# A change to a kernel

A Trainium2 kernel in raw Bass. Each change is traced through the code before it is run; then its result is given, and at the end why.

## The inputs

The reference program's inputs, by name, type and shape:

~~~text
x: float32 [64, 64, 128]
ctx_1024: float32 [64, 64, 128]
mask_BxS2_bk0: bool [64, 64]
L0_attn_params: float32 [16, 36]
L0_attn_Wv: float32 [128, 128]
L0_attn_bv: float32 [128]
L0_attn_Wo: float32 [128, 128]
L0_attn_bo: float32 [128]
L0_xattn_W_Q: float32 [128, 1024]
L0_xattn_W_K: float32 [128, 1024]
L0_xattn_W_V: float32 [128, 1024]
L0_xattn_W_O: float32 [1024, 128]
L0_ffn_Wqkv: float32 [6, 128, 3072]
L0_ffn_q_scale: float32 [6, 64]
L0_ffn_k_scale: float32 [6, 64]
L0_ffn_Wo: float32 [6, 1024, 128]
L0_ffn_ln_g: float32 [6, 128]
L0_ffn_ln_b: float32 [6, 128]
L0_ffn_W1: float32 [6, 128, 682]
L0_ffn_b1: float32 [6, 682]
L0_ffn_W2: float32 [6, 341, 128]
L0_ffn_b2: float32 [6, 128]
~~~

## The kernel

This version passes the check below. Parts that the changes do not touch are left out, as marked.

~~~python
import numpy as np
from contextlib import ExitStack
import concourse.bass as bass
from concourse import mybir
FP32, BF16, I32, U8 = mybir.dt.float32, mybir.dt.bfloat16, mybir.dt.int32, mybir.dt.uint8
ALU = mybir.AluOpType
ACT = mybir.ActivationFunctionType
AX = mybir.AxisListType
BATCH, SEQ, DIM = 64, 64, 128
TILES = BATCH * SEQ // 128
HEADS, PAIRS = 16, 8
HD = 64
SD = DIM // HEADS
DEPTH, WINDOW = 6, 32
INNER = HEADS * HD
FF = int(DIM * 4 * 2 / 3)
FF_CHUNKS = [(c * 128, min(128, FF - c * 128)) for c in range(3)]
# ... lines 18 to 22 left out
def at_least(eng, sem, value):
    if not isinstance(value, int) or value > 0:
        eng.wait_ge(sem, value)
# ... lines 26 to 29 left out
def flat(ap):
    return ap.rearrange("p a b -> p (a b)")
def build(nc, x, ctx_in, mask, params, wvT, bv, woT_a, bo, wq, wk, wv, wo_x, wqkv, q_scale, k_scale, wo,
          ln_gT, ln_bT, w1, b1T, w2, b2, c_ident, c_shift, c_causal, c_rot, c_heads8, out):
    es = ExitStack()
    with es:
        def sb(name, shape, dt=FP32):
            return es.enter_context(nc.sbuf_tensor(name, shape, dt))
        def sem(name):
            return es.enter_context(nc.semaphore(name))
# ... lines 40 to 42 left out
        m.wqkv, m.q_scale, m.k_scale, m.wo, m.ln_gT, m.ln_bT = wqkv, q_scale, k_scale, wo, ln_gT, ln_bT
        m.w1, m.b1T, m.w2, m.b2, m.c_ident, m.c_shift = w1, b1T, w2, b2, c_ident, c_shift
        m.c_causal, m.c_rot, m.c_heads8, m.out = c_causal, c_rot, c_heads8, out
# ... lines 46 to 51 stand in the diff
        m.W2 = sb("W2", [128, 2, 3 * DIM])
        m.ident = sb("ident", [128, 128])
# ... lines 54 to 60 stand in the diff
        m.b1col = sb("b1col", [128, 2, 3, DEPTH])
        m.ones = sb("ones", [1, 128])
# ... lines 63 to 77 left out
        m.mask8 = sb("mask8", [128, BATCH * SEQ // 4], I32)
        m.maskb = sb("maskb", [128, BATCH * SEQ], BF16)
        m.ctx_sb = sb("ctx_sb", [128, 4, DIM])
# ... lines 81 to 100 stand in the diff
        m.OT = sb("OT", [128, 2, 1024])
        m.ys = sb("ys", [128, 2, DIM])
# ... lines 103 to 112 left out
        m.psum = es.enter_context(nc.psum_tensor("bank", [128, 4096], FP32))
        m.bank = [m.psum[:, n * 512:(n + 1) * 512] for n in range(8)]
        m.self_V = flat(m.sq[:, :, :])[:, 0:576].rearrange("p (t b c n) -> p t b c n", t=4, b=2, n=SD + 1)
        m.self_xm = m.OT[:, :, 0:512].rearrange("p t (b n) -> p t b n", b=2)
# ... lines 117 to 130 stand in the diff
        cross_attention(nc, sem, m)
        local(nc, sem, m)
# ... lines 133 to 153 left out
def late_loads(m):
    loads = [
        (m.causal, m.c_causal), (m.rot[:, :, :, :], m.c_rot), (m.gcol[:, :], m.ln_gT), (m.bcol[:, :], m.ln_bT),
        (m.mask8[:, :], m.mask.to_broadcast([128, BATCH * SEQ // 4])),
    ]
    for side in range(2):
# ... lines 160 to 171 stand in the diff
    made, turned, copied = sem("setup_made"), sem("setup_turned"), sem("setup_copied")
    x_tiles = m.x.rearrange("(t b) s d -> (b s) t d", b=2)
    first = [(m.ident[:, :], m.c_ident), (m.heads8[:, :], m.c_heads8), (m.wvT_sb[:, :], m.wvT), (m.woT_sb[:, :], m.woT_a),
             (m.bvcol[:, :], m.bv.rearrange("o p -> p o")), (m.borow[:, :], m.bo)]
    @m.sync.append
    def _(sp):
        sp.dma_start(m.X[:, 0:8, :], x_tiles[:, 0:8, :]).then_inc(m.x_in[0], 16)
        sp.wait_ge(zeroed, 1)
        for i in range(SD):
            off = i * (i + 1) // 2
            sp.dma_start(m.tril[i:128:SD, 0:i + 1], m.params[:, off:off + i + 1],
                         allow_slow_non_contiguous=True).then_inc(tril_in, 16)
    @m.gpsimd.append
    def _(pool):
# ... lines 186 to 188 left out
        pool.memset(m.spare[:, :], 0.0)
        pool.memset(m.H[:, :, :, :], 1.0)
# ... lines 191 to 197 stand in the diff
        dve.wait_ge(tril_in, 16 * SD)
        dve.tensor_tensor(m.trilbd[:, :].rearrange("p (h j) -> p h j", j=SD),
                          m.tril[:, :].unsqueeze(1).to_broadcast([128, HEADS, SD]),
                          m.heads8[:, :].unsqueeze(2).to_broadcast([128, HEADS, SD]), ALU.mult).then_inc(made, 1)
        dve.tensor_reduce(m.head_in4[:, :], m.heads8[:, :].rearrange("p (g j) -> p j g", j=4), AX.X, ALU.add)
        dve.wait_ge(turned, 2)
# ... lines 204 to 212 left out
    def _(act):
        for dst, src in first:
            act.dma_start(dst, src, allow_slow_non_contiguous=True).then_inc(early, 16)
        act.wait_ge(turned, 1)
        act.activation(m.trilT[:, :], m.bank[0][:, 0:128], ACT.Copy).then_inc(copied, 1)
        act.wait_ge(turned, 3)
# ... lines 219 to 224 stand in the diff
    sp.dma_start(m.WO[:, par, :].rearrange("p (c n) -> p c n", n=DIM),
                 m.wo[l, :, :].rearrange("(c p) n -> p c n", p=128)).then_inc(m.w_out, 16)
def load_first_ff(sp, m, l):
    sp.dma_start(m.W1[:, :], m.w1[l, :, :]).then_inc(m.w_1, 16)
def load_second_ff(sp, m, l, par):
    at, rows = FF_CHUNKS[2]
# ... lines 231 to 234 left out
def self_attention(nc, sem, m):
    N = TILES
    b = m.bank
    V_BANK, OUT, TURNED_IN, SCORE_SIDE, O_TURNED = b[6], b[7], b[5], b[7], b[6]
    PT_BANK = (b[4], b[5])
# ... lines 240 to 247 left out
    s.scores, s.mx, s.less, s.probs = sem("self_scores"), sem("self_mx"), sem("self_less"), sem("self_probs")
    s.p_turned, s.p_copied = sem("self_p_turned"), sem("self_p_copied")
    s.o, s.inverse, s.normal = sem("self_o"), sem("self_inverse"), sem("self_normal")
    s.o_turned, s.o_copied, s.wo, s.y1 = sem("self_o_turned"), sem("self_o_copied"), sem("self_wo"), sem("self_y1")
    s.stats, s.var, s.vare, s.pow = sem("self_stats"), sem("self_var"), sem("self_vare"), sem("self_pow")
    s.rstd, s.xn = sem("self_rstd"), sem("self_xn")
    def exists(t):
        return 0 <= t < N
    @m.sync.append
    def _(sp):
# ... lines 258 to 260 left out
        for dst, src in m.late_loads:
            sp.dma_start(dst, src).then_inc(m.late_in, 16)
        for dst, w in ((m.WA[:, 1, 0:INNER], m.wq), (m.WA[:, 1, INNER:2 * INNER], m.wk), (m.cross_wv, m.wv)):
            sp.dma_start(dst, w).then_inc(m.cross_w, 16)
# ... lines 265 to 267 left out
            load_input_weights(sp, m, 0, 0, c)
        load_value_weights(sp, m, 0)
# ... lines 270 to 275 stand in the diff
        def turned(dst, src):
            return nc.tensor.transpose(dst, src, m.ident[:, :])
        def head_outputs(t):
            if exists(t):
                pe.wait_ge(s.p_copied, 2 * t + 2)
                pe.wait_ge(s.v_copied, t + 1)
                for c in range(PAIRS):
                    for e, bb in ((0, 0), (1, 1), (0, 1), (1, 0)):
                        rows, q = slice(64 * e, 64 * e + 64), slice(64 * bb, 64 * bb + 64)
                        at = c * 128 + bb * 64
                        last = mm(o_all[q, e, c, :], m.PT[rows, t % 2, at:at + 64], m.self_V[rows, t % 4, bb, c, :],
# ... lines 287 to 289 left out
        def scores(t):
            if exists(t):
# ... lines 292 to 294 left out
                for bb in range(2):
                    for g in range(4):
                        rows = slice(32 * g, 32 * g + 32)
                        last = mm(b[g][64 * bb:64 * bb + 64, 0:256], m.self_tT[rows, t % 2, bb * 64:bb * 64 + 64],
# ... lines 299 to 352 left out
        def copy(dst, src):
            return nc.scalar.activation(dst, src, ACT.Copy)
# ... lines 355 to 401 left out
    def _(dve):
        tt = nc.vector.tensor_tensor
# ... lines 404 to 431 left out
        def less_maximum(t):
            if exists(t):
# ... lines 434 to 437 left out
                tt(m.P[:, t % 2, :].rearrange("p (g j k) -> p g j k", j=4, k=SEQ), s_all,
                   mx.unsqueeze(3).to_broadcast([128, 4, 4, SEQ]), ALU.subtract).then_inc(s.less, 1)
        def constants_made(i):
# ... lines 441 to 444 left out
            elif 1 <= i < 5:
# ... lines 446 to 457 stand in the diff
            added(i - 4)
            outputs_normal(i - 3)
            less_maximum(i - 1)
    @m.gpsimd.append
    def _(pool):
        tt = nc.gpsimd.tensor_tensor
# ... lines 464 to 495 left out
def cross_attention(nc, sem, m):
    N = TILES
    b = m.bank
    S_BANK, QT_BANK, KT_BANK = (b[0], b[3]), (b[1], b[2]), (b[0], b[3])
    V_BANK, PT_BANK, PV_BANK = (b[5], b[1]), (b[6], b[7]), (b[2], b[4])
    OUT, TURNED_IN = b[7], b[4]
    WQ, WK, WV, WO = m.WA[:, 1, 0:INNER], m.WA[:, 1, INNER:2 * INNER], m.cross_wv, m.WO[:, 1, :]
# ... lines 503 to 507 left out
    s.q, s.q_copied, s.k, s.k_copied = pair("q"), pair("q_copied"), pair("k"), pair("k_copied")
    s.v, s.v_copied = pair("v"), pair("v_copied")
    s.scores, s.mx, s.less, s.probs = sem("cross_scores"), pair("mx"), pair("less"), pair("probs")
    s.row_sum, s.inverse, s.normal = pair("row_sum"), pair("inverse"), pair("normal")
    s.p_turned, s.p_copied = pair("p_turned"), pair("p_copied")
# ... lines 513 to 518 stand in the diff
    @m.sync.append
    def _(sp):
        ctx_tiles = m.ctx_in.rearrange("(t b) s d -> t (b s) d", b=2)
        for t in range(N):
# ... lines 523 to 525 left out
    def _(pe):
        mm = nc.tensor.matmul
        def turned(dst, src):
            return nc.tensor.transpose(dst, src, m.ident[:, :])
# ... lines 530 to 535 left out
        def out_projection(t):
            if exists(t):
                pe.wait_ge(s.o_copied[0], t + 1)
                pe.wait_ge(s.o_copied[1], t + 1)
                for c in range(PAIRS):
                    at = (c % 2) * 512 + c // 2 * 128
                    last = mm(OUT[:, 0:128], m.OT[:, t % 2, at:at + 128], WO[:, c * 128:(c + 1) * 128],
                              start=(c == 0), stop=(c == PAIRS - 1))
                last.then_inc(s.wo, 1)
        def queries(t, j):
            if exists(t):
                pe.wait_ge(s.x_copied, t + 1)
                if t == 0:
                    pe.wait_ge(m.cross_w, 64)
                if j == 0:
                    at_least(pe, s.v_copied[1], t)
                for n in range(4):
                    at = j * 512 + n * 128
                    last = mm(QT_BANK[j][:, n * 128:(n + 1) * 128], WQ[:, at:at + 128], m.xsT[:, t % 2, :],
                              start=True, stop=True)
                last.then_inc(s.q[j], 1)
# ... lines 557 to 629 left out
    def _(act):
        def copy(dst, src):
            return nc.scalar.activation(dst, src, ACT.Copy)
# ... lines 633 to 636 left out
        def queries_out(t, j):
            if exists(t):
                act.wait_ge(s.q[j], t + 1)
                copy(m.qT[:, t % 2, j * 512:(j + 1) * 512], QT_BANK[j][:, :]).then_inc(s.q_copied[j], 1)
# ... lines 641 to 648 left out
        def exponents(t, a):
            if exists(t):
                act.wait_ge(s.less[a], t + 1)
                part = m.P[:, t % 2, a * 512:(a + 1) * 512]
# ... lines 653 to 667 left out
        for i in range(N + 3):
# ... lines 669 to 681 left out
            probs_out(i - 1, 1)
# ... lines 683 to 688 stand in the diff
        def by_head(ap):
            return ap.rearrange("p (n k) -> p n k", k=SEQ)
        def less_maximum(t, a):
            if exists(t):
                mx = m.mx[:, 8 * a:8 * a + 8]
                dve.wait_ge(s.scores, 2 * t + 2)
                nc.vector.tensor_reduce(mx, by_head(S_BANK[a][:, :]), AX.X, ALU.max).then_inc(s.mx[a], 1)
# ... lines 696 to 706 left out
        def added(t):
            if exists(t):
# ... lines 709 to 712 left out
                dve.wait_ge(s.y1, t + 1)
# ... lines 714 to 716 left out
        for i in range(N + 2):
            inverse_sums(i - 1, 1)
            inverse_sums(i - 1, 0)
# ... lines 720 to 725 stand in the diff
        def probs_scaled(t, a):
            if exists(t):
                pool.wait_ge(s.inverse[a], t + 1)
                part = m.P[:, t % 2, a * 512:(a + 1) * 512].rearrange("p (n k) -> p n k", k=SEQ)
                tt(part, part, m.inv_sum[:, t % 2, 8 * a:8 * a + 8].unsqueeze(2).to_broadcast([128, 8, SEQ]),
                   ALU.mult).then_inc(s.normal[a], 1)
        def inverse_deviation(t):
            if exists(t):
                one = slice(t % 2, t % 2 + 1)
                pool.wait_ge(s.var, t + 1)
                nc.gpsimd.tensor_scalar(m.vare[:, :], m.mv[:, t % 2, 1:2], EPS, None, ALU.add).then_inc(s.vare, 1)
                at_least(pool, s.xn, t - 1)
                pool.wait_ge(s.vare, t + 1)
                tt(m.rstd[:, one], m.vare[:, :], m.minus_half[:, :], ALU.pow).then_inc(s.pow, 1)
# ... lines 740 to 745 stand in the diff
            inverse_deviation(i - 2)
QUERIES, KEYS = 0, 1
STORED = 4
LAST = 8
class Counted:
    def __init__(self, sem, order):
        self.sem, self.order = sem, order
    def upto(self, part, tiles):
        return len(self.order) * (tiles - 1) + self.order.index(part) + 1 if tiles > 0 else 0
def local(nc, sem, m):
    N = TILES * DEPTH
# ... lines 757 to 763 stand in the diff
        return Counted(sem("local_" + name), order)
    four = ((QUERIES, 0), (QUERIES, 1), (KEYS, 0), (KEYS, 1))
    s = Names()
# ... lines 767 to 776 stand in the diff
    s.inverse, s.normal = counted("inverse", 1, 0), counted("normal", 1, 0)
    s.p_turned, s.p_moved = counted("p_turned", 1, 0), [sem("local_p_moved_even"), sem("local_p_moved_odd")]
    s.o, s.o_copied, s.wo, s.y1 = sem("local_o"), counted("o_copied", 1, 0), sem("local_wo"), sem("local_y1")
# ... lines 780 to 784 left out
    def exists(t):
        return 0 <= t < N
    def tile_of(buf, t):
        return buf[:, t % TILES, :]
    def layer(t):
        return t // TILES
# ... lines 791 to 850 left out
    def _(pe):
        mm = nc.tensor.matmul
        def turned(dst, src):
            return nc.tensor.transpose(dst, src, m.ident[:, :])
        def input_turned(t):
            if exists(t):
                pe.wait_ge(s.ystat[t % 2], 48 * (t // 2) + 48)
                at_least(pe, s.o_copied.sem, s.o_copied.upto(0, t - 4))
                turned(TURNED_IN[:, 0:128], m.ystat[:, t % 2, :]).then_inc(s.x_turned, 1)
        def ff_out(t):
# ... lines 861 to 913 stand in the diff
                    pe.wait_ge(m.w_v, 16 * layer(t) + 16)
                    at_least(pe, s.xn_copied, t - 5)
                    if t < 7:
                        pe.wait_ge(s.rotated.sem, s.rotated.upto((QUERIES, 1), t + 1))
                else:
                    at_least(pe, s.k_copied.sem, s.k_copied.upto(0, t))
                mm(V_BANK[j][:, :], m.xsT[:, t % 2, :], m.WV[:, j * 512:(j + 1) * 512], start=True, stop=True)\
# ... lines 921 to 928 stand in the diff
                crossed = ((0, 0), (1, 1), (0, 1), (1, 0))
                for a, bb in crossed:
                    half = slice(64 * a, 64 * a + 64)
                    mm(S_BANK[a][64 * bb:64 * bb + 64, :], m.identb[half, half], m.causalb[half, :],
                       start=True, stop=False)
# ... lines 934 to 940 stand in the diff
        def ff_in(t):
            if exists(t):
                pe.wait_ge(s.xn_copied, t + 1)
                pe.wait_ge(m.w_1, 16 * layer(t) + 16)
                pe.wait_ge(s.v_copied.sem, s.v_copied.upto(0, min(t + 8, N)))
# ... lines 946 to 948 left out
                for c, (at, rows) in enumerate(FF_CHUNKS):
                    for side, off in ((0, FF), (1, 0)):
                        last = mm(FF_BANK[c][0:rows, side * 128:(side + 1) * 128], m.W1[:, off + at:off + at + rows],
                                  m.xnT[:, t % 2, :], start=True, stop=True)
                    last.then_inc(s.ff, 1)
        def head_outputs(t):
            if exists(t):
# ... lines 956 to 960 left out
                for hp in range(PAIRS):
                    for bb, a in ((0, 0), (1, 1), (0, 1), (1, 0)):
                        rows, head, vals = slice(64 * bb, 64 * bb + 64), slice(64 * a, 64 * a + 64), (2 * hp + a) * 64
                        probs = m.Z[rows, t % 2, a, 0:3:2, hp * 32:hp * 32 + 32]
                        last = mm(PV_BANK[bb][head, hp * 64:hp * 64 + 64], m.V[rows, t % 4, vals:vals + 64], probs,
# ... lines 966 to 968 left out
        def out_projection(t):
            if exists(t):
# ... lines 971 to 973 left out
                for c in range(PAIRS):
                    last = mm(OUT[:, 0:128], m.OT[:, t % 2, c * 128:c * 128 + 128], wo[:, c * 128:(c + 1) * 128],
                              start=(c == 0), stop=(c == PAIRS - 1))
                last.then_inc(s.wo, 1)
        def normal_turned(t):
            if exists(t):
                pe.wait_ge(s.xn, t + 1)
                pe.wait_ge(s.rotated.sem, s.rotated.upto((QUERIES, 1), min(t + 7, N)))
                turned(TURNED_OUT[:, 0:128], m.xn[:, t % 2, :]).then_inc(s.xn_turned, 1)
        for i in range(N + LAST + 1):
            input_turned(i)
# ... lines 985 to 997 stand in the diff
            values(i, 0)
            scores(i - 1)
            ff_in(i - 7)
    @m.scalar.append
    def _(act):
        def copy(dst, src):
            return nc.scalar.activation(dst, src, ACT.Copy)
# ... lines 1005 to 1008 left out
        def outputs_out(t, e):
            if exists(t):
                act.wait_ge(s.o, 2 * t + 2)
                copy(m.OT[:, t % 2, :].rearrange("p (c b q) -> p b c q", b=2, q=SEQ)[:, e, :, :],
                     PV_BANK[e][:, :].rearrange("p (c q) -> p c q", q=SEQ)).then_inc(s.o_copied.sem, 1)
        def normal_out(t):
            if exists(t):
                act.wait_ge(s.xn_turned, t + 1)
                nc.scalar.activation(m.xnT[:, t % 2, :], TURNED_OUT[:, 0:128], ACT.Identity,
                                     scale=m.gcol[:, layer(t):layer(t) + 1], bias=m.bcol[:, layer(t):layer(t) + 1])\
                    .then_inc(s.xn_copied, 1)
# ... lines 1020 to 1031 stand in the diff
                copy(m.kT[:, t % 2, j * 512:(j + 1) * 512], KT_BANK[j][:, :]).then_inc(s.k_copied.sem, 1)
        def exponents(t, a):
            if exists(t):
                act.wait_ge(s.scaled.sem, s.scaled.upto(a, t + 1))
                part = m.P[:, t % 2, a * 512:(a + 1) * 512]
                nc.scalar.activation(part, part, ACT.Exp, scale=8.0).then_inc(s.probs.sem, 1)
        def values_out(t, bb):
            if exists(t):
                act.wait_ge(s.v.sem, s.v.upto(bb, t + 1))
                copy(m.V[:, t % 4, bb * 512:(bb + 1) * 512], V_BANK[bb][:, :]).then_inc(s.v_copied.sem, 1)
        def normalised(t):
            if exists(t):
# ... lines 1044 to 1053 stand in the diff
                    act.wait_ge(s.ff, 3 * t + c + 1)
                    nc.scalar.activation(m.G[0:rows, t % 2, c, :], FF_BANK[c][0:rows, 0:128], ACT.Gelu,
                                         bias=m.b1col[0:rows, 1, c, layer(t):layer(t) + 1]).then_inc(s.gelu, 1)
                if t + 6 < N:
                    nc.scalar.activation(m.spare[:, :], m.minus_half[:, :], ACT.Exp)
        for i in range(N + LAST + 1):
            input_out(i)
# ... lines 1061 to 1072 stand in the diff
            values_out(i, 1)
            exponents(i - 2, 1)
            outputs_out(i - 4, 1)
            outputs_out(i - 4, 0)
# ... lines 1077 to 1082 stand in the diff
        def attention_added(t):
            if exists(t):
                dve.wait_ge(s.wo, t + 1)
                y = tile_of(m.Y, t)
                tt(y, y, OUT[:, 0:128], ALU.add).then_inc(s.y1, 1)
        def ff_added(t):
            if exists(t):
                dve.wait_ge(s.w2, t + 1)
                y = tile_of(m.Y, t)
                tt(y, y, FF_OUT[:, 0:128], ALU.add).then_inc(s.y, 1)
                if layer(t) == DEPTH - 1:
# ... lines 1094 to 1130 stand in the diff
                nc.vector.tensor_scalar(m.seed[:, t % 2, :], bits, -1.0, RSQRT_MAGIC, ALU.mult, ALU.add)\
                    .then_inc(s.seed, 1)
        def by_head(ap):
            return ap.rearrange("p (n k) -> p n k", k=SEQ)
        def maximum(t, a):
            if exists(t):
                dve.wait_ge(s.scores, 2 * t + 2)
# ... lines 1138 to 1162 left out
        def gated(t):
            if exists(t):
                for c, (_, rows) in enumerate(FF_CHUNKS):
                    dve.wait_ge(s.gelu, 3 * t + c + 1)
                    nc.vector.scalar_tensor_tensor(
                        out=m.H[0:rows, t % 2, c, :], in0=FF_BANK[c][0:rows, 128:256],
# ... lines 1169 to 1181 stand in the diff
            seeded(i)
            maximum(i - 1, 0)
# ... lines 1184 to 1193 left out
    def _(pool):
        tt = nc.gpsimd.tensor_tensor
        def wide(small):
            return small.unsqueeze(2).to_broadcast([128, 8, HD])
        def by_head(ap):
            return ap.rearrange("p (n k) -> p n k", k=HD)
# ... lines 1200 to 1216 stand in the diff
                pool.wait_ge(s.less.sem, s.less.upto(a, t + 1))
                part = by_head(m.P[:, t % 2, a * 512:(a + 1) * 512])
                tt(part, part, wide(m.rn[:, t % 4, a:16:2]), ALU.mult).then_inc(s.scaled.sem, 1)
        def probs_scaled(t, a):
            if exists(t):
                pool.wait_ge(s.inverse.sem, s.inverse.upto(a, t + 1))
                part = by_head(m.P[:, t % 2, a * 512:(a + 1) * 512])
# ... lines 1224 to 1270 left out
    half = np.arange(0, HD, 2, dtype=f32)
# ... lines 1272 to 1274 left out
    base = ((half + f32(0.4 * HD)) / f32(1.4 * HD)).astype(f32)
# ... lines 1276 to 1279 left out
    rot = np.stack([np.stack([cos * scale, sin * scale], 1), np.stack([cos / scale, sin / scale], 1)], 1)
    c["c_rot"] = np.ascontiguousarray(np.tile(rot, (2, 1, 1, 1)), dtype=f32)
    c["c_heads8"] = (t[:, None] // SD == np.arange(HEADS)[None, :]).astype(f32)
    return c
def kernel(**inputs):
# ... lines 1285 to 1297 left out
    for name, v in arrays.items():
        v = np.ascontiguousarray(v)
        feeds["in_" + name] = v
        aps.append(nc.dram_tensor("in_" + name, v.shape, mybir.dt.from_np(v.dtype), kind="ExternalInput").ap())
    aps.append(nc.dram_tensor("out_0", (BATCH, SEQ, DIM), FP32, kind="ExternalOutput").ap())
# ... lines 1303 to 1305 left out
~~~

## The check

Each version is built for the chip and then run in the instruction-level simulator with its race detector on. The run must end, and the outputs must be finite and agree with the reference within bounds. A version can fail by a data race, a semaphore race, a deadlock, NaN or inf, wrong values, a read of memory that it has not written, or a refusal by the build. The simulator fills memory that was never written with NaN and refuses most reads of bytes that still belong to an earlier tile. The race detector takes semaphore waits and drains, with what follows from them, as order. Queue order serves between TensorE's matmuls and transposes, except in the row-tile case below; on another engine it does not order a compute instruction's write after an earlier compute instruction's read, whatever the distance. It also counts as data races, when nothing orders them, two engines on one PSUM bank and 32-partition quadrant, reads included; two matmuls from different row tiles of one tiling mode into one bank and quadrant; and two Pool instructions in which different Q7 cores both read or both write the same 16 partitions, the cores being counted from each operand's start partition. A wait on an engine's compute instruction covers its earlier compute instructions. Most reads of SBUF or PSUM bytes last written under another tensor's name are refused, padding included.

## Change 1, to the kernel above

~~~diff
--- before.py
+++ after.py
@@ -46,6 +46,7 @@
         m.X = sb("X", [128, TILES, DIM])
         m.Y = sb("Y", [128, TILES, DIM])
         m.WA = sb("WA", [128, 2, 2 * INNER])
+        m.WQ = sb("WQ", [128, 2, INNER])
         m.WV = sb("WV", [128, INNER])
         m.WO = sb("WO", [128, 2, PAIRS * DIM])
         m.W1 = sb("W1", [128, 2 * FF])
@@ -54,7 +55,12 @@
         m.identb = sb("identb", [128, 128], BF16)
         m.causalb = sb("causalb", [128, 512], BF16)
         m.rot = sb("rot", [128, 2, 2, HD])
-        m.tables = sb("tables", [128, DEPTH, 2, 2, 2, HD // 2])
+        m.tables = sb("tables", [128, DEPTH, 2, 2, HD // 2])
+        m.q_tables = sb("q_tables", [128, DEPTH, 2, SEQ])
+        m.q_rot = sb("q_rot", [128, 2, SEQ])
+        m.q_scol = sb("q_scol", [128, DEPTH])
+        m.in_head = sb("in_head", [128, 2, 32])
+        m.qlenT = sb("qlenT", [128, 128])
         m.heads8 = sb("heads8", [128, HEADS])
         m.gcol = sb("gcol", [128, DEPTH])
         m.bcol = sb("bcol", [128, DEPTH])
@@ -81,20 +87,21 @@
         m.ystat = sb("ystat", [128, 2, DIM])
         m.xcT = sb("xcT", [128, 2, 256])
         m.sq = sb("sq", [128, 2, 1024])
-        m.ss = sb("ss", [128, 2, 32])
+        m.ss = sb("ss", [128, 2, 16])
         m.ssm = sb("ssm", [128, 2, 32])
         m.bits = sb("bits", [128, 2, 32], I32)
         m.seed = sb("seed", [128, 2, 32], I32)
         m.rn = sb("rn", [128, 4, 32])
         m.rn_a = sb("rn_a", [128, 32])
         m.rn_b = sb("rn_b", [128, 32])
-        m.R = sb("R", [128, 2, 2, 1024])
-        m.qT = sb("qT", [128, 2, 1024])
+        m.RK = sb("RK", [128, 2, 1024])
+        m.RQ = sb("RQ", [128, 2, 2, 1024])
+        m.qT = m.RQ[:, :, 0, :]
         m.kT = sb("kT", [128, 2, 1024])
         m.V = sb("V", [128, 4, 1024])
         m.P = sb("P", [128, 2, 1024])
         m.mx = sb("mx", [128, 16])
-        m.PT = sb("PT", [128, 2, 1024])
+        m.PT = m.RK
         m.row_sum = sb("row_sum", [128, 16])
         m.inv_sum = sb("inv_sum", [128, 2, 16])
         m.Z = sb("Z", [128, 2, 2, 3, 256])
@@ -117,14 +124,18 @@
         m.self_tT = m.xnT[:, :, :]
         m.xsT, m.ctxT = m.xcT[:, :, 0:128], m.xcT[:, :, 128:256]
         m.cross_wv = m.V[:, 3, :]
-        m.scales = flat(m.kT[:, :, :])[:, 0:4 * DEPTH * HD].rearrange("p (n s l d) -> p n s l d", n=2, s=2, l=DEPTH)
+        m.scales = flat(m.kT[:, :, :])[:, 0:2 * DEPTH * HD].rearrange("p (s l d) -> p s l d", s=2, l=DEPTH)
         m.causal = m.qT[:, 0, 0:512]
         m.x_in = [sem(f"x_in_{n}") for n in range(4)]
         m.late_in = sem("late_in")
+        m.q_rot_in = sem("q_rot_in")
         m.cross_w = sem("cross_weights")
+        m.w_q = sem("local_w_q")
+        m.order_queries = lambda act, l: order_queries(nc, act, m, l)
         m.w_in, m.w_v, m.w_out = sem("local_w_in"), sem("local_w_v"), sem("local_w_out")
         m.w_1, m.w_2 = sem("local_w_1"), sem("local_w_2")
         m.late_loads = late_loads(m)
+        m.q_loads = query_loads(m)
         m.sync, m.tensor, m.scalar, m.vector, m.gpsimd = [], [], [], [], []
         setup(nc, sem, m)
         self_attention(nc, sem, m)
@@ -160,12 +171,20 @@
         for c, (at, rows) in enumerate(FF_CHUNKS):
             loads.append((m.b1col[0:rows, side, c, :], m.b1T[side * FF + at:side * FF + at + rows, :]))
     half = HD // 2
-    for n, s in enumerate((m.q_scale, m.k_scale)):
-        wide = s.rearrange("l (a d) -> a l d", a=1)
-        loads.append((m.scales[:, n, 0, :, :], wide.to_broadcast([128, DEPTH, HD])))
-        for to, frm in ((0, half), (half, 0)):
-            loads.append((m.scales[:, n, 1, :, to:to + half],
-                          wide[:, :, frm:frm + half].to_broadcast([128, DEPTH, half])))
+    wide = m.k_scale.rearrange("l (a d) -> a l d", a=1)
+    loads.append((m.scales[:, 0, :, :], wide.to_broadcast([128, DEPTH, HD])))
+    for to, frm in ((0, half), (half, 0)):
+        loads.append((m.scales[:, 1, :, to:to + half], wide[:, :, frm:frm + half].to_broadcast([128, DEPTH, half])))
+    return loads
+def query_loads(m):
+    half, loads = HD // 2, []
+    for a in range(2):
+        for z in range(2):
+            rows = slice(64 * a + z, 64 * a + 64, 2)
+            own, other = slice(z * half, z * half + half), slice((1 - z) * half, (1 - z) * half + half)
+            loads.append((m.q_scol[rows, :], m.q_scale[:, own].rearrange("l d -> d l")))
+            loads.append((m.q_rot[rows, 0, :], m.c_rot[0:SEQ, 0, 0, own].rearrange("t d -> d t")))
+            loads.append((m.q_rot[rows, 1, :], m.c_rot[0:SEQ, 0, 1, other].rearrange("t d -> d t")))
     return loads
 def setup(nc, sem, m):
     early, zeroed, tril_in = sem("setup_early"), sem("setup_zeroed"), sem("setup_tril_in")
@@ -191,7 +210,6 @@
         pool.memset(m.self_V, 1.0)
         pool.memset(m.ystat[:, :, :], 0.0)
         pool.memset(m.ys[:, :, :], 0.0)
-        pool.memset(m.Z[:, :, :, :, :], 0.0)
     @m.vector.append
     def _(dve):
         dve.wait_ge(early, 16 * len(first))
@@ -219,6 +237,11 @@
         act.activation(m.wqk[:, :], m.bank[1][:, 0:128], ACT.Copy)
 def load_input_weights(sp, m, l, par, c):
     sp.dma_start(m.WA[:, par, c * 512:(c + 1) * 512], m.wqkv[l, :, c * 512:(c + 1) * 512]).then_inc(m.w_in, 16)
+def order_queries(nc, act, m, l):
+    act.wait_ge(m.w_in, 64 * l + 64)
+    nc.scalar.activation(m.WQ[:, l % 2, :].rearrange("p (h d z) -> p h d z", z=2, d=32),
+                         m.WA[:, l % 2, 0:INNER].rearrange("p (h z d) -> p h d z", z=2, d=32), ACT.Copy)\
+        .then_inc(m.w_q, 1)
 def load_value_weights(sp, m, l):
     sp.dma_start(m.WV[:, :], m.wqkv[l, :, 2 * INNER:3 * INNER]).then_inc(m.w_v, 16)
 def load_output_weights(sp, m, l, par):
@@ -270,6 +293,8 @@
         load_output_weights(sp, m, 0, 0)
         load_first_ff(sp, m, 0)
         load_second_ff(sp, m, 0, 0)
+        for dst, src in m.q_loads:
+            sp.dma_start(dst, src, allow_slow_non_contiguous=True).then_inc(m.q_rot_in, 16)
     @m.tensor.append
     def _(pe):
         mm = nc.tensor.matmul
@@ -446,12 +471,12 @@
                 words = slice((i - 1) * 256, i * 256)
                 dve.tensor_scalar(m.maskb[:, (i - 1) * 1024:i * 1024], m.mask8[:, words].bitcast(U8), MASKED, None,
                                   ALU.mult)
-            elif 5 <= i < 13:
-                n, frm, s = (i - 5) // 4, (i - 5) // 2 % 2, (i - 5) % 2
+            elif 5 <= i < 9:
+                frm, s = (i - 5) // 2, (i - 5) % 2
                 to = frm if s == 0 else 1 - frm
                 at = slice(to * HD // 2, (to + 1) * HD // 2)
-                tt(m.tables[:, :, n, frm, s, :], m.scales[:, n, s, :, at],
-                   m.rot[:, n, s, at].unsqueeze(1).to_broadcast([128, DEPTH, HD // 2]), ALU.mult)
+                tt(m.tables[:, :, frm, s, :], m.scales[:, s, :, at],
+                   m.rot[:, 1, s, at].unsqueeze(1).to_broadcast([128, DEPTH, HD // 2]), ALU.mult)
         for i in range(N + 5):
             input_statistics(i)
             constants_made(i - 10)
@@ -513,6 +538,7 @@
     s.o, s.o_copied, s.wo, s.y1 = sem("cross_o"), pair("o_copied"), sem("cross_wo"), sem("cross_y1")
     m.cross_y1 = s.y1
     s.stats, s.var, s.vare, s.pow = sem("cross_stats"), sem("cross_var"), sem("cross_vare"), sem("cross_pow")
+    s.in_head = sem("cross_in_head")
     s.rstd, s.xn = sem("cross_rstd"), sem("cross_xn")
     def exists(t):
         return 0 <= t < N
@@ -683,6 +709,8 @@
             probs_out(i - 1, 0)
             exponents(i, 1)
             outputs_out(i - 1, 1)
+            if i == 16:
+                m.order_queries(act, 0)
     @m.vector.append
     def _(dve):
         tt = nc.vector.tensor_tensor
@@ -720,6 +748,17 @@
             added(i - 2)
             less_maximum(i, 1)
             less_maximum(i, 0)
+            if i == 15:
+                nc.vector.memset(m.in_head[:, :, :], 0.0).then_inc(s.in_head, 1)
+            if i == 16:
+                dve.wait_ge(s.in_head, 1)
+                for v in range(2):
+                    nc.vector.tensor_reduce(m.in_head[:, v, 2 * v:2 * v + 2],
+                                            m.heads8[:, :].rearrange("p (a h) -> p a h", a=2), AX.X, ALU.add)
+                dve.wait_ge(m.q_rot_in, 16 * len(m.q_loads))
+                tt(m.q_tables[:, :, :, :].rearrange("p l s t -> p l (s t)"),
+                   m.q_rot[:, :, :].rearrange("p s t -> p (s t)").unsqueeze(1).to_broadcast([128, DEPTH, 2 * SEQ]),
+                   m.q_scol[:, :].unsqueeze(2).to_broadcast([128, DEPTH, 2 * SEQ]), ALU.mult)
     @m.gpsimd.append
     def _(pool):
         tt = nc.gpsimd.tensor_tensor
@@ -740,6 +779,7 @@
                 pool.wait_ge(s.pow, t + 1)
                 nc.gpsimd.tensor_scalar(m.nmr[:, one], m.mv[:, t % 2, 0:1], m.rstd[:, one], -1.0, ALU.mult, ALU.mult)\
                     .then_inc(s.rstd, 1)
+        pool.memset(m.Z[:, :, :, :, :], 0.0)
         for i in range(N + 2):
             probs_scaled(i - 1, 1)
             probs_scaled(i - 1, 0)
@@ -757,7 +797,7 @@
     b = m.bank
     QK_BANK = {(QUERIES, 0): 6, (QUERIES, 1): 5, (KEYS, 0): 7, (KEYS, 1): 1}
     TURNED_IN, TURNED_OUT = b[6], b[5]
-    KT_BANK, QT_BANK, V_BANK = (b[2], b[4]), (b[0], b[3]), (b[2], b[5])
+    KT_BANK, V_BANK, LENGTHS = (b[2], b[4]), (b[2], b[5]), b[0]
     S_BANK, PV_BANK = (b[0], b[7]), (b[4], b[6])
     OUT, FF_BANK, FF_OUT = b[4], (b[2], b[1], b[3]), b[3]
     def counted(name, *order):
@@ -767,10 +807,12 @@
     s.ystat, s.ys = ([sem(f"local_{name}_even"), sem(f"local_{name}_odd")] for name in ("ystat", "ys"))
     s.x_turned, s.x_copied = sem("local_x_turned"), sem("local_x_copied")
     s.qk, s.squared, s.rotated = counted("qk", *four), counted("squared", (QUERIES, 0), (QUERIES, 1), (KEYS, 1), (KEYS, 0)), counted("rotated", *four)
-    s.summed, s.seed, s.lengths = counted("summed", QUERIES, KEYS), sem("local_seed"), sem("local_lengths")
-    s.q_added, s.k_added, s.k_scaled = sem("local_q_added"), sem("local_k_added"), counted("k_scaled", 1, 0)
+    s.summed, s.seed, s.lengths = sem("local_summed"), sem("local_seed"), sem("local_lengths")
+    s.q_lengths, s.q_lengths_copied = sem("local_q_lengths"), sem("local_q_lengths_copied")
+    s.q_lengths_turned, s.q_floor = sem("local_q_lengths_turned"), sem("local_q_floor")
+    s.q_added, s.k_added = [sem("local_q_added_even"), sem("local_q_added_odd")], sem("local_k_added")
+    s.k_scaled = counted("k_scaled", 1, 0)
     s.k_turned, s.k_copied = counted("k_turned", 1, 0), counted("k_copied", 1, 0)
-    s.q_turned, s.q_copied = counted("q_turned", 0, 1), counted("q_copied", 1, 0)
     s.v, s.v_copied = counted("v", 1, 0), counted("v_copied", 1, 0)
     s.scores, s.mx, s.less = sem("local_scores"), counted("mx", 0, 1), counted("less", 0, 1)
     s.scaled, s.probs, s.row_sum = counted("scaled", 0, 1), counted("probs", 1, 0), counted("row_sum", 0, 1)
@@ -861,53 +903,57 @@
             if exists(t):
                 pe.wait_ge(s.h, 3 * (t + 1))
                 pe.wait_ge(m.w_2, 48 * layer(t) + 48)
-                pe.wait_ge(s.q_copied.sem, s.q_copied.upto(1, min(t + 8, N)))
                 w2 = m.W2[:, layer(t) % 2, :]
                 for c, (_, rows) in enumerate(FF_CHUNKS):
                     n = rows + (c == 2)
                     last = mm(FF_OUT[:, 0:128], m.H[0:n, t % 2, c, :], w2[0:n, c * 128:(c + 1) * 128],
                               start=(c == 0), stop=(c == 2))
                 last.then_inc(s.w2, 1)
-        def heads_in(t, n, half):
-            base = n * INNER
-            cols = m.WA[:, layer(t) % 2, base:base + INNER].rearrange("p (h z d) -> p z h d", z=2, d=32)
-            mm(b[QK_BANK[n, half]][:, :], m.xsT[:, t % 2, :], cols[:, half, :, :], start=True, stop=True)\
-                .then_inc(s.qk.sem, 1)
-        def queries(t, half):
-            if exists(t):
-                if half == 0:
+        def queries(t, j):
+            if exists(t):
+                if j == 0:
                     pe.wait_ge(s.x_copied, t + 1)
-                    pe.wait_ge(m.w_in, 64 * layer(t) + 64)
+                    pe.wait_ge(m.w_q, layer(t) + 1)
                 else:
                     at_least(pe, s.v_copied.sem, s.v_copied.upto(1, t))
-                heads_in(t, QUERIES, half)
+                for n in range(4):
+                    at = j * 512 + n * 128
+                    last = mm(b[QK_BANK[QUERIES, j]][:, n * 128:(n + 1) * 128], m.WQ[:, layer(t) % 2, at:at + 128],
+                              m.xsT[:, t % 2, :], start=True, stop=True)
+                last.then_inc(s.qk.sem, 1)
+        def query_lengths(t):
+            if exists(t):
+                pe.wait_ge(s.squared.sem, s.squared.upto((QUERIES, 1), t + 1))
+                at_least(pe, s.less.sem, s.less.upto(0, t - 1))
+                for v in range(2):
+                    for g in range(4):
+                        at = (4 * v + g) * 128
+                        last = mm(LENGTHS[32 * g:32 * g + 32, 0:128], m.in_head[:, v, :], m.sq[:, QUERIES, at:at + 128],
+                                  start=(v == 0), stop=(v == 1))
+                last.then_inc(s.q_lengths, 1)
+        def query_lengths_turned(t):
+            if exists(t):
+                pe.wait_ge(s.q_lengths_copied, t + 1)
+                turned(LENGTHS[:, 128:256], m.qlenT[:, :]).then_inc(s.q_lengths_turned, 1)
         def keys(t, half):
             if exists(t):
                 if half == 0:
+                    pe.wait_ge(m.w_in, 64 * layer(t) + 64)
                     if t == 0:
                         pe.wait_ge(m.cross_y1, TILES)
                     at_least(pe, s.less.sem, s.less.upto(1, t - 1))
                 if t < 2:
                     at_least(pe, s.rotated.sem, s.rotated.upto((KEYS, half), t))
-                heads_in(t, KEYS, half)
+                cols = m.WA[:, layer(t) % 2, INNER:2 * INNER].rearrange("p (h z d) -> p z h d", z=2, d=32)
+                mm(b[QK_BANK[KEYS, half]][:, :], m.xsT[:, t % 2, :], cols[:, half, :, :], start=True, stop=True)\
+                    .then_inc(s.qk.sem, 1)
         def keys_turned(t, j):
             if exists(t):
                 pe.wait_ge(s.k_scaled.sem, s.k_scaled.upto(j, t + 1))
                 for n in range(4):
                     at = j * 512 + n * 128
-                    last = turned(KT_BANK[j][:, n * 128:(n + 1) * 128], m.R[:, KEYS, 0, at:at + 128])
+                    last = turned(KT_BANK[j][:, n * 128:(n + 1) * 128], m.RK[:, 0, at:at + 128])
                 last.then_inc(s.k_turned.sem, 1)
-        def queries_turned(t, j):
-            if exists(t):
-                pe.wait_ge(s.q_added, 16 * t + 16)
-                if j == 0:
-                    at_least(pe, s.less.sem, s.less.upto(0, t))
-                else:
-                    at_least(pe, s.h, 3 * (t - 6))
-                for n in range(4):
-                    at = j * 512 + n * 128
-                    last = turned(QT_BANK[j][:, n * 128:(n + 1) * 128], m.R[:, QUERIES, 0, at:at + 128])
-                last.then_inc(s.q_turned.sem, 1)
         def values(t, j):
             if exists(t):
                 if j == 1:
@@ -921,8 +967,9 @@
                     .then_inc(s.v.sem, 1)
         def scores(t):
             if exists(t):
-                pe.wait_ge(s.q_copied.sem, s.q_copied.upto(0, t + 1))
+                pe.wait_ge(s.q_added[t % 2], 32 * (t // 2) + 32)
                 pe.wait_ge(s.k_copied.sem, s.k_copied.upto(0, t + 1))
+                pe.wait_ge(s.q_floor, min(t + 2, N))
                 pe.wait_ge(s.rotated.sem, s.rotated.upto((KEYS, 0), min(t + 2, N)))
                 if t == N - 1:
                     pe.wait_ge(s.less.sem, s.less.upto(1, t))
@@ -934,7 +981,7 @@
                 for hp in range(PAIRS):
                     for a, bb in crossed:
                         head, at = slice(64 * a, 64 * a + 64), hp * 128 + bb * 64
-                        last = mm(S_BANK[a][64 * bb:64 * bb + 64, hp * 64:(hp + 1) * 64], m.qT[head, t % 2, at:at + 64],
+                        last = mm(S_BANK[a][64 * bb:64 * bb + 64, hp * 64:(hp + 1) * 64], m.RQ[head, t % 2, 0, at:at + 64],
                                   m.kT[head, t % 2, at:at + 64], start=False, stop=hp == PAIRS - 1)
                         if hp == PAIRS - 1 and (a, bb) in ((0, 1), (1, 0)):
                             last.then_inc(s.scores, 1)
@@ -985,13 +1032,13 @@
             out_projection(i - 5)
             queries(i, 0)
             queries(i, 1)
-            queries_turned(i - 1, 0)
-            queries_turned(i - 1, 1)
             keys(i, 0)
             keys(i, 1)
             keys_turned(i - 1, 1)
+            query_lengths(i)
             ff_out(i - 8)
             keys_turned(i - 1, 0)
+            query_lengths_turned(i)
             normal_turned(i - 6)
             head_outputs(i - 4)
             values(i, 1)
@@ -1020,12 +1067,22 @@
         def squares(t, n, half):
             if exists(t):
                 act.wait_ge(s.qk.sem, s.qk.upto((n, half), t + 1))
-                if (n, half) in ((QUERIES, 0), (KEYS, 1)):
-                    at_least(act, s.summed.sem, s.summed.upto(n, t))
-                by_half = m.sq[:, n, :].rearrange("p (h z d) -> p z h d", z=2, d=32)
-                nc.scalar.activation(by_half[:, half, :, :],
-                                     b[QK_BANK[n, half]][:, :].rearrange("p (h d) -> p h d", d=32), ACT.Square)\
-                    .then_inc(s.squared.sem, 1)
+                bank = b[QK_BANK[n, half]]
+                if n == QUERIES:
+                    if half == 0:
+                        at_least(act, s.q_lengths, t)
+                    nc.scalar.activation(m.sq[:, n, half * 512:(half + 1) * 512], bank[:, :], ACT.Square)\
+                        .then_inc(s.squared.sem, 1)
+                else:
+                    if half == 1:
+                        at_least(act, s.summed, t)
+                    by_half = m.sq[:, n, :].rearrange("p (h z d) -> p z h d", z=2, d=32)
+                    nc.scalar.activation(by_half[:, half, :, :], bank[:, :].rearrange("p (h d) -> p h d", d=32),
+                                         ACT.Square).then_inc(s.squared.sem, 1)
+        def query_lengths_out(t):
+            if exists(t):
+                act.wait_ge(s.q_lengths, t + 1)
+                copy(m.qlenT[:, :], LENGTHS[:, 0:128]).then_inc(s.q_lengths_copied, 1)
         def keys_out(t, j):
             if exists(t):
                 act.wait_ge(s.k_turned.sem, s.k_turned.upto(j, t + 1))
@@ -1044,10 +1101,6 @@
                 act.wait_ge(s.rstd, t + 1)
                 nc.scalar.activation(m.xn[:, t % 2, :], m.ys[:, t % 2, :], ACT.Identity,
                                      scale=m.rstd[:, t % 2:t % 2 + 1], bias=m.nmr[:, t % 2:t % 2 + 1]).then_inc(s.xn, 1)
-        def queries_out(t, j):
-            if exists(t):
-                act.wait_ge(s.q_turned.sem, s.q_turned.upto(j, t + 1))
-                copy(m.qT[:, t % 2, j * 512:(j + 1) * 512], QT_BANK[j][:, :]).then_inc(s.q_copied.sem, 1)
         def gates(t):
             if exists(t):
                 for c, (_, rows) in enumerate(FF_CHUNKS):
@@ -1061,12 +1114,11 @@
             gates(i - 8)
             squares(i, QUERIES, 0)
             squares(i, QUERIES, 1)
-            queries_out(i - 1, 1)
-            queries_out(i - 1, 0)
             keys_out(i - 1, 1)
             squares(i, KEYS, 1)
             if i == 0:
                 m.cross_tail()
+            query_lengths_out(i)
             normal_out(i - 6)
             squares(i, KEYS, 0)
             keys_out(i - 1, 0)
@@ -1077,6 +1129,8 @@
             values_out(i, 0)
             exponents(i - 2, 0)
             normalised(i - 5)
+            if i % TILES == 20 and i + TILES < N:
+                m.order_queries(act, i // TILES + 1)
     @m.vector.append
     def _(dve):
         tt = nc.vector.tensor_tensor
@@ -1094,37 +1148,50 @@
                     x = tile_of(m.X, t)
                     dve.wait_ge(s.y, t + 1)
                     tt(x, x, y, ALU.add).then_inc(s.final, 1)
-        def rotary(t, n, half):
-            if exists(t):
-                dve.wait_ge(s.squared.sem, s.squared.upto((n, half), t + 1))
+        def query_rotary(t, j):
+            if exists(t):
+                dve.wait_ge(s.squared.sem, s.squared.upto((QUERIES, j), t + 1))
+                if j == 0:
+                    at_least(dve, s.scores, 2 * (t - 1))
+                both = m.RQ[:, t % 2, :, j * 512:(j + 1) * 512].rearrange("p s (n k) -> p s n k", k=SEQ)
+                src = b[QK_BANK[QUERIES, j]][:, :].rearrange("p (n k) -> p n k", k=SEQ)
+                tt(both, src.unsqueeze(1).to_broadcast([128, 2, 8, SEQ]),
+                   m.q_tables[:, layer(t), :, :].unsqueeze(2).to_broadcast([128, 2, 8, SEQ]), ALU.mult)\
+                    .then_inc(s.rotated.sem, 1)
+        def key_rotary(t, half):
+            if exists(t):
+                dve.wait_ge(s.squared.sem, s.squared.upto((KEYS, half), t + 1))
                 if half == 0:
-                    if n == QUERIES:
-                        at_least(dve, s.q_turned.sem, s.q_turned.upto(1, t))
-                    elif t < 7:
-                        at_least(dve, s.k_turned.sem, s.k_turned.upto(0, t))
-                dst = m.R[:, n, 0, half * 32:half * 32 + 32]
-                both = bass.AP(dst.tensor, dst.offset, [dst.ap[0], [1056 if half == 0 else 992, 2], [64, 16], [1, 32]])
-                src = b[QK_BANK[n, half]][:, :].rearrange("p (h d) -> p h d", d=32)
-                tab = m.tables[:, layer(t), n, half, :, :]
+                    at_least(dve, s.k_turned.sem, s.k_turned.upto(0, t))
+                dst = m.RK[:, 0, half:half + 1]
+                both = bass.AP(dst.tensor, dst.offset, [dst.ap[0], [1025 if half == 0 else 1023, 2], [64, 16], [2, 32]])
+                src = b[QK_BANK[KEYS, half]][:, :].rearrange("p (h d) -> p h d", d=32)
+                tab = m.tables[:, layer(t), half, :, :]
                 tt(both, src.unsqueeze(1).to_broadcast([128, 2, 16, 32]), tab.unsqueeze(2).to_broadcast([128, 2, 16, 32]),
                    ALU.mult).then_inc(s.rotated.sem, 1)
+        def query_floor(t):
+            if exists(t):
+                dve.wait_ge(s.q_lengths_turned, t + 1)
+                sums = LENGTHS[:, 128:256].rearrange("p (g r) -> p g r", r=32)[:, :, 0:4]
+                nc.vector.tensor_scalar(m.ssm[:, t % 2, 0:16].rearrange("p (v g a) -> p v g a", v=2, a=2),
+                                        sums.rearrange("p g (v a) -> p v g a", a=2), 1e-24, None, ALU.max)\
+                    .then_inc(s.q_floor, 1)
         def statistics(t):
             if exists(t):
                 dve.wait_ge(s.ys[t % 2], 48 * (t // 2) + 48)
                 nc.vector.bn_stats(m.stats[:, :], m.ys[:, t % 2, :]).then_inc(s.stats, 1)
                 dve.wait_ge(s.stats, t + 1)
                 nc.vector.bn_aggr(m.mv[:, t % 2, :], m.stats[:, :]).then_inc(s.var, 1)
-        def squares_summed(t, n):
-            if exists(t):
-                dve.wait_ge(s.squared.sem, s.squared.upto((n, 1 - n), t + 1))
-                nc.vector.tensor_reduce(m.ss[:, t % 2, 16 * n:16 * n + 16],
-                                        m.sq[:, n, :].rearrange("p (h d) -> p h d", d=HD), AX.X, ALU.add)\
-                    .then_inc(s.summed.sem, 1)
+        def squares_summed(t):
+            if exists(t):
+                dve.wait_ge(s.squared.sem, s.squared.upto((KEYS, 0), t + 1))
+                nc.vector.tensor_reduce(m.ss[:, t % 2, :], m.sq[:, KEYS, :].rearrange("p (h d) -> p h d", d=HD), AX.X,
+                                        ALU.add).then_inc(s.summed, 1)
         def seeded(t):
             if exists(t):
                 ssm, bits = m.ssm[:, t % 2, :], m.bits[:, t % 2, :]
-                dve.wait_ge(s.summed.sem, s.summed.upto(KEYS, t + 1))
-                nc.vector.tensor_scalar(ssm, m.ss[:, t % 2, :], 1e-24, None, ALU.max).then_inc(s.seed, 1)
+                dve.wait_ge(s.summed, t + 1)
+                nc.vector.tensor_scalar(ssm[:, 16:32], m.ss[:, t % 2, :], 1e-24, None, ALU.max).then_inc(s.seed, 1)
                 dve.wait_ge(s.seed, 3 * t + 1)
                 nc.vector.tensor_scalar(bits, ssm.bitcast(I32), 1, None, ALU.arith_shift_right).then_inc(s.seed, 1)
                 dve.wait_ge(s.seed, 3 * t + 2)
@@ -1169,13 +1236,13 @@
                         scalar=m.b1col[0:rows, 0, c, layer(t):layer(t) + 1],
                         in1=m.G[0:rows, t % 2, c, :], op0=ALU.add, op1=ALU.mult).then_inc(s.h, 1)
         for i in range(N + LAST + 1):
-            rotary(i, QUERIES, 0)
-            rotary(i, QUERIES, 1)
+            query_rotary(i, 0)
+            query_rotary(i, 1)
             statistics(i - 5)
-            squares_summed(i, QUERIES)
-            rotary(i, KEYS, 0)
-            rotary(i, KEYS, 1)
-            squares_summed(i, KEYS)
+            key_rotary(i, 0)
+            query_floor(i)
+            key_rotary(i, 1)
+            squares_summed(i)
             probs_turned(i - 3, 1)
             probs_turned(i - 3, 0)
             ff_added(i - 8)
@@ -1200,17 +1267,19 @@
         def queries_added(t):
             if exists(t):
                 pool.wait_ge(s.rotated.sem, s.rotated.upto((QUERIES, 1), t + 1))
-                pool.dma_start(m.R[:, QUERIES, 0, :], m.R[:, QUERIES, 1, :], accum_op=ALU.add).then_inc(s.q_added, 16)
+                for z in range(2):
+                    pool.dma_start(m.RQ[z:128:2, t % 2, 0, :], m.RQ[1 - z:128:2, t % 2, 1, :], accum_op=ALU.add)\
+                        .then_inc(s.q_added[t % 2], 16)
         def keys_added(t):
             if exists(t):
                 pool.wait_ge(s.rotated.sem, s.rotated.upto((KEYS, 1), t + 1))
-                pool.dma_start(m.R[:, KEYS, 0, :], m.R[:, KEYS, 1, :], accum_op=ALU.add).then_inc(s.k_added, 16)
+                pool.dma_start(m.RK[:, 0, :], m.RK[:, 1, :], accum_op=ALU.add).then_inc(s.k_added, 16)
         def keys_scaled(t, j):
             if exists(t):
                 if j == 1:
                     pool.wait_ge(s.k_added, 16 * t + 16)
                     pool.wait_ge(s.lengths, 12 * t + 12)
-                part = by_head(m.R[:, KEYS, 0, j * 512:(j + 1) * 512])
+                part = by_head(m.RK[:, 0, j * 512:(j + 1) * 512])
                 tt(part, part, wide(m.rn[:, t % 4, 16 + 8 * j:24 + 8 * j]), ALU.mult).then_inc(s.k_scaled.sem, 1)
         def scores_scaled(t, a):
             if exists(t):
~~~

### Trace

1. The diff, hunk by hunk.
- Buffers: `WQ`, `q_tables`, `q_rot`, `q_scol`, `in_head` and `qlenT` are new. `tables` and `ss` are halved. `R` becomes `RK` plus `RQ`, `qT` becomes a view of `RQ`, and `PT` becomes `RK`.
- Loads: `scales` keeps keys only. `query_loads` adds 12 DMAs on `q_rot_in`.
- The `Z` memset moves from setup to cross Pool.
- `order_queries` (ACT, `w_q`) permutes `WA` columns into `WQ`.
- Cross DVE builds `in_head` and `q_tables`.
- Local PE: queries come out transposed, squares are summed by matmul into b[0], and the query transposes are removed.
- Local ACT loses `queries_out` and gains `query_lengths_out`. Local DVE gets new rotary and floor functions. Pool gets two accumulating DMAs per tile for the queries.

2. Space per partition.
- Added: 8192 (`WQ`) + 3072 + 512 + 24 + 256 + 512, and 8192 net for `R` becoming `RK` and `RQ`.
- Removed: 3072 (`tables`), 128 (`ss`), 8192 (`qT`), 8192 (`PT`).
- The net is about 1.2 KiB. The total cannot be formed.

3. Does the new feature order agree on both sides?
- `WQ` column h*64+2d+z takes `WA` column h*64+z*32+d.
- Keys, half 0: slot 0 starts at 0 and slot 1 at 1025, with steps 64 and 2, so the rotated partner lands at 2d+1. Half 1: slot 0 starts at 1 and slot 1 at 1024. The highest element is 1025+960+62 = 2047, inside the row.
- Both operands put pair member a at partition 64a+2d+z, so they agree.

4. Rotary values.
- Row z of `RQ` slot 1 holds x[z]·scale[z]·sin[1-z]. The DMA `m.RQ[z:128:2, t % 2, 0, :]` from `m.RQ[1 - z:128:2, t % 2, 1, :]` gives row z the term x[1-z]·scale[1-z]·sin[z].
- The old tables held scale[frm]·sin[to], the same product. Both slices have 64 partitions, and the two DMAs write disjoint rows.
- Accumulation issued from GpSimd is legal by the Trainium skill's DMA page.

5. Lengths.
- Chunk 4v+g feeds rows 32g+2v+a of b[0]. `in_head[:, v, 2v:2v+2]` is 1 where p//64 == a, and the rest is zero from the memset.
- The v=0 matmul starts each quadrant and v=1 adds. The Trainium skill's PSUM page puts the zero region at bank × quadrant, so the four groups do not clear one another.
- After the transpose, `query_floor` writes head 8v+2g+a, which `m.rn[:, t % 4, a:16:2]` reads by head. The values hold.

6. Is b[0] safe?
- At PE trip i, `query_lengths(i)` waits for `less` part 0 of tile i-2, the last scores there. ACT copies, PE waits `q_lengths_copied`, DVE reads, and `scores(i-1)` waits `s.q_floor` at i+1.
- At t=1 the `less` wait is empty. Is `query_floor(0)` finished? `keys_turned(0,1)` precedes `query_lengths(1)` and waits `k_scaled`, which follows `lengths` 12, which follows the seed issued after the floor. Closed.
- At t=N-1 the floor wait is N, which is reached.

7. `ssm` reuse.
- `query_floor(t)` writes `ssm[:, t % 2, 0:16]`. Through `q_lengths(t)` it follows `less(t-2)`, scores(t-2), `k_copied`, `k_scaled` and `lengths` of tile t-2.
- `bits` reads all 32 columns after a wait on the seed, a later DVE instruction than the floor.

8. `sq` and `RQ` reuse.
- `squares(t, QUERIES, 0)` waits `q_lengths` ≥ t. Key squares wait `summed` ≥ t.
- `query_rotary(t, 0)` waits scores ≥ 2(t-1), so tile t-2 is done. Those scores waited `q_added[t % 2]` ≥ 32*(t//2)+32, both DMAs in full. Parity semaphores keep tiles t and t+1 apart.

9. Aliases on entry.
- `RK` holds cross `PT`. The first `key_rotary` follows local `keys(0)`, which waits `m.cross_y1` = TILES and stands behind all cross PE reads.
- `RQ` holds cross `qT`. Local query squares wait on a PE instruction after the cross reads. Each alias is one tensor name.

10. First reads.
- `q_tables` waits 16*12 = 192 on `q_rot_in`.
- `in_head` waits for its memset before the reduces. PE reaches it after `cross_y1` = 32, which covers the DVE work at i=16.
- `Z` is zeroed before the cross Pool loop. The local `Z` writer waits on later Pool work.

11. `order_queries`.
- Layer 0 runs at cross i=16, and layers 1 to 5 at i%32 == 20. `WQ` is double-buffered, and the layer l-1 readers ended at least 20 tiles before.
- `WA` is read by ACT, then `w_q`, then PE, then `qk`, so a reload gated on PE follows.
- The SP waits before each next-layer load are left out. The double-buffered `WA` frees a half one layer ahead, so a load by tile 20 is feasible.

12. Waits removed with `queries_turned`.
- At trip i it waited `s.h` ≥ 3(i-7), that is `gated(i-8)`. It guarded b[3], and also stood before `keys(i, 1)`, which writes b[1] = FF_BANK[1].
- Does something else hold b[1]? `x_copied` precedes `gates(i-8)` on ACT, so it does not. `keys(i, 0)` waits `less` part 1 of tile i-2, a DVE instruction of trip i-1. `gated(i-8)` must also be in trip i-1, since `ff_added(i-8)` needs its result.
- If `gated` precedes that `less`, both readers are covered, because `gated` waits all `gelu`. If it follows, b[1] has a race. The DVE lines after `maximum(i-1, 0)` are left out.
- b[2] and b[3] are safe: `keys_turned(i-1, 0)` and `ff_out` stand behind the wait on `s.h`.

13. Deadlock, middle trip.
- PE `query_lengths(i)` needs ACT Q1 squares, issued earlier in ACT's trip. `query_lengths_out(i)` needs only that and K1 squares.
- `query_floor(i)` needs the transpose, which needs `k_scaled(i-1)` from seeds of trip i-1. `key_rotary(i, 0)` needs `keys_turned(i-1, 0)`, which does not need DVE's trip i. No cycle appears.

14. Weighing. Values, first writes and the new b[0] sharing close. The riskiest new access is the b[0] chain, closed by `pe.wait_ge(s.q_floor, min(t + 2, N))`. The open place is b[1] in `keys(i, 1)`, resting on the unseen place of `gated` against `less`. No printed line shows a fault, so the forecast is a narrow pass, with a PSUM bank race the alternative.

Verdict before the run: it passes the check (chance of passing: 56 in 100).

### Result

The version failed with a data race.

~~~text
PsumBankConflict: PSUM bank conflict (core 0): PE WRITE(bank) and the earlier DVE READ(bank) both use PSUM bank 4, partitions 0-31, and nothing orders them: the earlier instruction is DVE instruction #5606 and engine PE is only synchronized with DVE instructions through #5600.
Prior Instruction I-59203 : DVE TensorTensor wait:S[local_wo]>=188 out=[dt.float32@Y_set+3456:[[4096, 128], [1, 128]]] in=[dt.float32@Y_set+3456:[[4096, 128], [1, 128]], dt.float32@bank_set+2048:[[4096, 128], [1, 128]]] op=AluOpType.add  update:S[local_y1]++1
Current Instruction I-37591 :  PE Matmult wait:S[local_k_scaled]>=383 out=[dt.float32@bank_set+2048:[[4096, 128], [1, 128]]] in=[dt.float32@ident_set:[[128, 128], [1, 128]], dt.float32@RK_set+512:[[2048, 128], [1, 128]]] start_tensor_calc=True stop_tensor_calc=True is_transpose=True tile_size=(128, 128) tile_position=(0, 0) 
~~~

## Trying a fix

PE's `local_k_scaled` >= 383 is `upto(1, 192)`, so the write is `keys_turned(191, 1)` in trip 192. DVE's `local_wo` >= 188 is `attention_added(187)`, reading `OUT`, which is `b[4]`, also `KT_BANK[1]`. PE issues `out_projection(187)` at the head of that same trip, then transposes into the bank. PE knows DVE only through #5600; the read is #5606. The removed `queries_turned(191, ...)` stood between them and waited for `less` of tile 190 and `s.h` >= 555, late DVE work of trip 191. In earlier trips `queries(i, ...)` and `keys(i, ...)` still bring later DVE order; at trip 192 both are empty. A repair has to order `attention_added(t - 4)` before `keys_turned(t, 1)`. Its own count, `s.y1` >= t-3, does so without relying on the left-out DVE call order.

~~~diff
--- before.py
+++ after.py
@@ -950,4 +950,6 @@
         def keys_turned(t, j):
             if exists(t):
+                if j == 1:
+                    at_least(pe, s.y1, t - 3)
                 pe.wait_ge(s.k_scaled.sem, s.k_scaled.upto(j, t + 1))
                 for n in range(4):
~~~

At t=191 the wait is for 188, exactly the increment of the named read. Its projection is issued earlier in the same PE trip, and `statistics(i - 5)` puts `attention_added(i - 5)` in an earlier DVE trip, so no cycle is seen. In the tail `b[3]` and `b[2]` stand behind `s.h`, and `b[0]` behind `s.q_floor` and `less`. No space is added. The remaining risk is a left-out tail access that also relied on `queries_turned`. Chance of passing: 84 in 100.

The patched version passed the check.

The run confirms that ordering `attention_added(187)` before `keys_turned(191, 1)` clears the report; the patched version was not run on a chip. The wait cures the race and keeps the change. It stands at every tile from 4 on, though the failing run reported nothing before trip 192; a wait at the last tile alone would be a narrower place. `less` of tile 190 follows `maximum(190, 0)`, so it is late DVE work of trip 191; where it and `gated` stand against `attention_added` is in left-out lines. The try also named `queries(i, ...)` as bringing later DVE order; of the printed waits in `queries` and `keys` at trip i, only `less` in `keys(i, 0)` names a late DVE count.

## Why change 1 failed

Two engines on one PSUM bank and quadrant need an order between them, by the check's rule and by the Trainium skill's PSUM page. DVE's wait on `local_wo` orders its read after the projection; it does not order that read before PE's next write to the bank.

Before the change, the waits of `queries_turned(191, ...)` on `less` and `s.h` stood there. That version passed, so at least one of them covered the add; which one depends on left-out DVE lines.

A chip can be harmed where the two accesses overlap in time: that page says a TensorE write against a VectorE access in one bank and quadrant raises `PSUM_COLLISION`, with wrong reads. The transpose also overwrites the same 128 columns.

The trace in hindsight. Step 12 went wrong. It listed what `queries_turned` protected as b[3] and b[1], then added b[2], and never examined b[4], although `OUT, FF_BANK, FF_OUT = b[4], ...` and `KT_BANK ... = (b[2], b[4])` are printed. Its use of the wait in `keys(i, 0)` is sound in form for b[1], since the write in `keys(i, 1)` vanishes together with that wait. For b[4] it is not: `keys_turned(i - 1, 1)` still runs at trip 192, where `exists(i)` is false and the wait is gone. Step 13 traced only a middle trip; running trip 192 as well would have shown the fault.

Step 11 names the wrong readers, without effect on the verdict: `WQ[:, l % 2, :]` last held layer l-2, whose readers ended about 20 tiles before, while layer l-1 is still being read from the other half.

The b[1] suspicion in step 12 concerned `keys(i, 1)`. The patch adds no wait at that place, and the patched version raised no report there. Step 14 is false where it names b[1] as the open place: b[4] was open too.

To carry over. When a change removes a block from a pipelined PE loop, list every bank that later PE writes reuse and rerun the drain trips, where guards inside `exists(i)` vanish while `i - 1` and `i - 5` stages still run.
